# A change to a kernel

A Trainium2 kernel in raw Bass. Each change is traced through the code before it is run; then its result is given, and at the end why.

## The inputs

From the reference program:

~~~python
kernel_name = 'mk_vit_tower_d1_tok_img2048_r4_cd74d9'
~~~

The reference program's inputs, by name, type and shape:

~~~text
x: float32 [16, 256, 64, 2]
L0_tok_log_dt: float32 [256]
L0_tok_B_ri: float32 [256, 64, 2]
L0_tok_inv_A_real: float32 [256, 64]
L0_tok_A_imag: float32 [256, 64]
L0_attn_w_qkv: float32 [512, 1536]
L0_attn_b_qkv: float32 [1536]
L0_attn_pool_q: float32 [4, 512]
L0_attn_w_lm_qkv: float32 [512, 1536]
L0_attn_b_lm_qkv: float32 [1536]
L0_attn_w_lm_out: float32 [512, 512]
L0_attn_b_lm_out: float32 [512]
L0_attn_w_l2t_q: float32 [512, 512]
L0_attn_b_l2t_q: float32 [512]
L0_attn_w_l2t_out: float32 [512, 512]
L0_attn_b_l2t_out: float32 [512]
L0_attn_w_lm_kv: float32 [512, 1024]
L0_attn_b_lm_kv: float32 [1024]
L0_attn_w_out: float32 [512, 512]
L0_attn_b_out: float32 [512]
L0_attn_w_gate: float32 [512, 32]
L0_attn_b_gate: float32 [32]
L0_ffn_w_gate: float32 [2048, 512]
L0_ffn_w_up: float32 [2048, 512]
L0_ffn_w_down: float32 [512, 2048]
~~~

## The kernel

This version passes the check below. Parts that the changes do not touch are left out, as marked.

~~~python
import math
from contextlib import ExitStack, contextmanager
import concourse.bass as bass
import numpy as np
from concourse import mybir
ALU = mybir.AluOpType
ACT = mybir.ActivationFunctionType
AX = mybir.AxisListType
F32 = mybir.dt.float32
BF16 = mybir.dt.bfloat16
FP8 = mybir.dt.float8e4
U32 = mybir.dt.uint32
P = 128
BATCH = 16
# ... lines 15 to 17 left out
H = 32
# ... lines 19 to 24 left out
I = 2048
KC = D // P
# ... lines 27 to 69 left out
    def __init__(self, eng, sem, per=0, turn=None):
        self.eng, self.sem, self.per, self.turn, self.n = eng, sem, per, turn, 0
# ... lines 72 to 81 left out
class PerTile:
    def __init__(self, sem, per=1):
        self.sem, self.per = sem, per
    def credit(self, eng):
        eng.sem_inc(self.sem, 2 * self.per)
    def upto(self, t, j=None):
        return t * self.per + (2 * self.per + (self.per if j is None else j))
    def done(self, t, back):
        return t * self.per + (3 - back) * self.per
def tokenizer(nc, A, consts_d, h_d):
# ... lines 92 to 94 left out
    with ctx:
        def sb(name, shape, dt=F32):
            return ctx.enter_context(nc.sbuf_tensor(name, shape, dt))
        def sem(name):
            return nc.alloc_semaphore(name)
# ... lines 100 to 168 left out
        def _(act):
# ... lines 170 to 177 left out
            for ri in range(2):
                for a in range(2):
                    src = xin[:, a].rearrange("p c (n r) -> p c n r", r=2)[:, :, :, ri]
                    for e in range(2):
                        ins = act.activation(xdup[:, ri, a, :, e * NST:(e + 1) * NST], src, ACT.Copy)
                    ins.then_inc(s_xd, 1)
            for k in range(16):
                ri, q, a = k // 8, k % 4, (k % 8) // 4
                act.wait_ge(s_xtr, k + 1)
                act.activation(X[:, ri, a * P:(a + 1) * P, 4 * q:4 * q + 4],
                               ps[(k + 2) % 8][:].rearrange("p (q t) -> p t q", q=4), ACT.Copy).then_inc(s_ev, 1)
# ... lines 189 to 196 left out
            def phases(ch):
                if ch >= 2:
                    act.wait_ge(nf_ready, ch - 1)
                for t in range(CH):
                    ins = act.activation(ph[:, ch % 2, t], c("iota_a"), ACT.Copy,
                                         scale=par[:, 1, ch * CH + t:ch * CH + t + 1])
                ins.then_inc(ph_ready, 1)
            def tokens(ch):
# ... lines 205 to 207 left out
                for k in range(2):
                    ins = act.activation(hs[:, ch % 2, 8 * k:8 * k + 8], ps[ch % 2 * 2 + k][:].rearrange(
                        "p (t a) -> p t a", t=8), ACT.Copy)
# ... lines 211 to 224 left out
        def _(dve):
# ... lines 226 to 237 left out
            st.mark(dve.tensor_scalar(mz, zr, -1.0, 1.0, ALU.mult, ALU.add))
            st.mark(dve.tensor_scalar(pz, zr, 1.0, None, ALU.add))
# ... lines 240 to 243 left out
            st.mark(dve.tensor_tensor(dd, dd, zz, ALU.add))
            st.mark(dve.tensor_tensor(nn, nn, zz, ALU.add))
# ... lines 246 to 267 left out
            st(dve.tensor_tensor(gim, gim, t2, ALU.add))
# ... lines 269 to 276 left out
            for sel, turn in ((s1, 0.25), (s2, 0.5)):
                st(dve.tensor_scalar(t1, u, -2.0, turn, ALU.mult, ALU.add))
                st(dve.tensor_tensor(t1, t1, sel, ALU.mult))
                st(dve.tensor_tensor(u, u, t1, ALU.add))
            st(dve.tensor_scalar(t1, zi, 0.0, None, ALU.is_lt))
            st(dve.tensor_scalar(t1, t1, -2.0, 1.0, ALU.mult, ALU.add))
# ... lines 283 to 295 left out
            st(dve.tensor_scalar(c64[:, 2], par[:, 1], 64.0, ROUND, ALU.mult, ALU.add))
# ... lines 297 to 300 left out
            for w in range(2):
                st(dve.tensor_scalar(W[:, w], WB, c("off_w")[:, w:w + 1], ROUND, ALU.add, ALU.add))
# ... lines 303 to 318 left out
            st(dve.tensor_tensor(Pb[:, 0], Pb[:, 0], WA, ALU.add))
# ... lines 320 to 322 left out
            def fractions(ch):
# ... lines 324 to 326 left out
                st(dve.tensor_scalar(nf[:, ch % 2], ph[:, ch % 2], c("off_r"), ROUND, ALU.add, ALU.add))
# ... lines 328 to 330 left out
            for ch in range(NCH):
# ... lines 332 to 340 left out
                dve.tensor_tensor(L[:, u, 0], L[:, u, 0], L[:, u, 1], ALU.add).then_inc(l_ready, 1)
# ... lines 342 to 380 left out
class PoolAttention:
    def __init__(self, nc, ctx, name):
        def sb(n, shape, dt=F32):
            return ctx.enter_context(nc.sbuf_tensor(f"{name}_{n}", shape, dt))
        def count(n, per=1):
            return PerTile(nc.alloc_semaphore(f"{name}_{n}"), per)
# ... lines 387 to 392 left out
        self.zeroed = nc.alloc_semaphore(f"{name}_zeroed")
        self.scores = count("scores")
        self.max = count("max")
        self.exp = count("exp")
        self.prob = count("prob")
        self.ptp = count("ptp")
        self.ptc = count("ptc")
        self.sums = count("sums")
        self.read = count("read")
        self.lm = count("lm")
    def credits(self, pe, act, dve):
        for eng, counts in ((pe, (self.scores, self.ptp, self.sums)), (act, (self.exp, self.ptc)),
                            (dve, (self.max, self.prob, self.read, self.lm))):
            if eng is not None:
                for q in counts:
                    q.credit(eng)
# ... lines 409 to 426 left out
    def scalar_copy(self, act, t, bank):
        act.wait_ge(self.ptp.sem, self.ptp.upto(t))
        act.wait_ge(self.sums.sem, self.sums.done(t, 1))
        for b in range(2):
            ins = act.activation(self.pT[b * S:(b + 1) * S, b], bank[b * S:(b + 1) * S, P:2 * P], ACT.Copy)
# ... lines 432 to 438 left out
    def vector_pick(self, dve, t, bank, headm, out):
        dve.wait_ge(self.sums.sem, self.sums.upto(t))
        dve.wait_ge(self.lm.sem, self.lm.done(t, 1))
# ... lines 442 to 445 left out
        for b in range(2):
            ins = dve.tensor_reduce(out(b), self.lmx[:, :, b].rearrange("p c h m -> p c m h"), AX.X, ALU.add)
        ins.then_inc(self.lm.sem, 1)
def attention_local(nc, A, K, h_s, q_s, k_s, v_s, o_s):
    ctx = ExitStack()
    with ctx:
        def sb(name, shape, dt=F32):
            return ctx.enter_context(nc.sbuf_tensor("al_" + name, shape, dt))
        def sem(name):
            return nc.alloc_semaphore("al_" + name)
        def count(name, per=1):
            return PerTile(sem(name), per)
# ... lines 458 to 503 left out
        hx_in = [count(f"hx_in{u}", 16) for u in range(2)]
        st_r, xn_r, xt_p, xT_r, vg_a, vg_b, vs_r, v_r, tg_r = (count(n) for n in (
            "stc", "xnc", "xtp", "xTc", "vga", "vgb", "vsc", "vc", "tgc"))
        k_p, q_p, kr_r, qr_r, ks_r, qs_r = (count(n) for n in ("kp", "qp", "ropek", "ropeq", "ksum", "qsum"))
        qT_p, qT_r, kT_p, kT_r, kbd_r, pv_p, o_r = (count(n) for n in (
            "qTp", "qTc", "kTp", "kTc", "kbdc", "pvp", "oc"))
        s_p = count("sp", 4)
        mx_r = count("mxc")
        sub_r = count("sub", 2)
        exp_r = count("exp", 4)
        pt_p = count("ptp", 4)
        pt_a = count("pta", 4)
        bk_r, bq_r, bv_r = (count(n) for n in ("bias_k", "bias_q", "bias_v"))
        s_bits = sem("bits")
        v_out, qk_out, o_out = ([count(f"{n}_out{T}", per) for T in range(2)] for n, per in (
            ("v", 16), ("qk", 32), ("o", 16)))
        s_d = sem("s_d")
        s_dset = sem("s_dset")
        s_tick = sem("s_tick")
        wq_in, wx_r, wv_r, we_r = count("wq_in", 48), count("wx"), count("wv"), count("we")
        wq_r, wt_p, wt_r = count("wq", 3), count("wtp", 3), count("wtr", 3)
# ... lines 525 to 531 left out
        def weight_targets(n):
            return (K.wgT[:, :, bass.ds(n * P, P)], K.wuT[:, :, bass.ds(n * P, P)],
                    K.wdT[:, bass.ds((n // 4) * KC, KC), bass.ds((n % 4) * P, P)])
# ... lines 535 to 540 left out
        def _(sp):
            for q in (*hx_in, *v_out, *qk_out, *o_out):
                q.credit(sp)
# ... lines 544 to 562 left out
            wq_in.credit(sp)
            def weights(n):
                sp.wait_ge(wv_r.sem, wv_r.done(n, 1))
# ... lines 566 to 572 left out
            def element(i, last=False):
                for T in range(2):
                    t = i * 2 + T
                    row = lambda x: x[bass.ds(t, 1)].rearrange("a p d -> (a p) d")
                    sp.wait_ge(v_r.sem, v_r.upto(t))
                    sp.dma_start(row(v_s), v[:, T]).then_inc(v_out[T].sem, 16)
                    sp.wait_ge(kT_r.sem, kT_r.upto(t))
                    sp.dma_start(row(k_s), kT[:, T].rearrange("p c t -> p (c t)")).then_inc(qk_out[T].sem, 16)
                    sp.wait_ge(qT_r.sem, qT_r.upto(t))
                    sp.dma_start(row(q_s), qT[:, T].rearrange("p c t -> p (c t)")).then_inc(qk_out[T].sem, 16)
                    if last:
                        pass
                    elif T == 0:
                        weights(i + 1)
                    else:
                        for U in range(2):
                            sp.wait_ge(xn_r.sem, xn_r.upto(i * 2 + 4 + U))
                            tokens(i + 3, U)
                    sp.wait_ge(o_r.sem, o_r.upto(t))
                    sp.dma_start(row(o_s), o[:, T]).then_inc(o_out[T].sem, 16)
            with sp.Fori(0, BATCH - 1) as i:
                element(i)
            element(BATCH - 1, True)
# ... lines 596 to 601 left out
        def _(pool):
            pool.memset(vbd[:], 0.0).then_inc(s_pset, 1)
            pool.memset(att.pT[:], 0.0).then_inc(att.zeroed, 1)
            ks_r.credit(pool)
            qs_r.credit(pool)
            def rope_sums(t):
                for part, ready, free, out in ((1, kr_r, kT_p, ks_r), (0, qr_r, qT_p, qs_r)):
                    pool.wait_ge(ready.sem, ready.upto(t))
                    pool.wait_ge(free.sem, free.done(t, 1))
                    heads = slice(part * H, (part + 1) * H)
                    pool.tensor_tensor(qk[:, part * D:(part + 1) * D].rearrange("p (h d) -> p h d", d=DH), r1[:, heads],
                                       r2[:, heads], ALU.add).then_inc(out.sem, 1)
# ... lines 614 to 619 left out
            def rounded(n, units, ls):
                pool.wait_ge(we_r.sem, we_r.upto(n))
                for u in units:
                    ls(pool.tensor_tensor(qv[:, u], qv[:, u], qe[:, u], ALU.add))
# ... lines 624 to 627 left out
            wv_r.credit(pool)
            wq_r.credit(pool)
            scaled(0)
            rope_sums(0)
            def element(i, last=False):
                ls = Steps(pool, s_pw, 6, i)
                for T in range(2):
                    pool.wait_ge(s_p.sem, s_p.upto(i * 2 + T))
                    rounded(i, (range(2), range(2, 3))[T], ls)
                    if last and T == 1:
                        continue
                    rope_sums(i * 2 + T + 1)
                    if T == 1:
                        scaled(i + 1)
                ls.end()
            with pool.Fori(0, BATCH - 1) as i:
                element(i)
            element(BATCH - 1, True)
        @block.scalar
        def _(act):
            for q in (xn_r, xT_r, vs_r, v_r, tg_r, qT_r, kT_r, kbd_r, exp_r, pt_a, wt_r, bk_r, bq_r, bv_r):
                q.credit(act)
# ... lines 650 to 652 left out
            def turned(t, T):
                act.wait_ge(xt_p.sem, xt_p.upto(t))
                act.activation(xT[:, T].rearrange("p c t -> p (c t)"), ps[:, 6], ACT.Copy).then_inc(xT_r.sem, 1)
            def normalised(t, T):
                act.wait_ge(xt_p.sem, xt_p.done(t, 2))
                act.activation(xn[:, T], hx[:, T], ACT.Identity, bias=nmr[:, T:T + 1], scale=y1[:, T:T + 1]
                               ).then_inc(xn_r.sem, 1)
            def values(t, i, T):
                act.wait_ge(vg_a.sem, vg_a.upto(t))
                act.wait_ge(v_out[T].sem, v_out[T].done(i, 1))
                act.activation(v[:, T, 0:half], ps[:, 2, 0:half], ACT.Copy)
                act.wait_ge(qr_r.sem, qr_r.done(t, 1))
                act.activation(tg[:], ps[:, 2, half:half + H], ACT.Tanh, scale=0.5).then_inc(tg_r.sem, 1)
                act.wait_ge(vg_b.sem, vg_b.upto(t))
                act.activation(v[:, T, half:], ps[:, 3, 0:half], ACT.Copy).then_inc(vs_r.sem, 1)
            def paired_values(t, T):
                act.wait_ge(vs_r.sem, vs_r.upto(t))
                vx = v[:, T].rearrange("p (c g r d) -> p g c r d", c=KC, g=4, r=2)
                for b in range(2):
                    for r in range(2):
                        ins = act.activation(vbd[r * S:(r + 1) * S, T, b, :, :, r, 0:DH],
                                             vx[b * S:(b + 1) * S, :, :, r], ACT.Copy)
                ins.then_inc(v_r.sem, 1)
            def weights_out(i, u, bank):
                act.wait_ge(wt_p.sem, wt_p.upto(i, u + 1))
                act.activation(weight_targets(i)[u], (ps[:, bank] if u == 1 else half_bank(bank)).rearrange(
                    "p (k r) -> p k r", k=KC), ACT.Copy
                               ).then_inc(wt_r.sem, 1)
            def key_bias():
                act.activation(ps[:, 5], bias_rows[:, D:2 * D], ACT.Copy).then_inc(bk_r.sem, 1)
            def query_bias():
                act.activation(ps[:, 4], bias_rows[:, 0:D], ACT.Copy).then_inc(bq_r.sem, 1)
            def value_bias():
                act.activation(ps[:, 2, 0:half + H], bias_rows[:, 2 * D:gate0 + H], ACT.Copy)
                act.activation(ps[:, 3, 0:half], bias_rows[:, gate0 + H:], ACT.Copy).then_inc(bv_r.sem, 1)
            act.wait_ge(s_bits, 1)
# ... lines 689 to 703 left out
            def element(i, last=False):
                for T in range(2):
# ... lines 706 to 708 left out
                    act.wait_ge(qk_out[T].sem, qk_out[T].done(i, 1))
                    act.activation(kT[:, T].rearrange("p c t -> p (c t)"), ps[:, 5], ACT.Copy).then_inc(kT_r.sem, 1)
                    act.wait_ge(s_p.sem, s_p.done(t, 1))
                    for r in range(2):
                        ins = act.activation(kbd[:, :, :, r].rearrange("p c b s -> p (c b) s"),
                                             ps[:, 5].rearrange("p (c s) -> p c s", s=S), ACT.Copy,
# ... lines 715 to 717 left out
                    act.activation(qT[:, T].rearrange("p c t -> p (c t)"), ps[:, 4], ACT.Copy).then_inc(qT_r.sem, 1)
# ... lines 719 to 743 left out
                    act.wait_ge(pt_p.sem, pt_p.done(t, 1))
# ... lines 745 to 750 left out
                    for g in range(4):
                        act.wait_ge(pt_p.sem, pt_p.upto(t, g + 1))
                        act.activation(pT[:, g], ps[:, g], ACT.Copy).then_inc(pt_a.sem, 1)
# ... lines 754 to 757 left out
            with act.Fori(0, BATCH - 1) as i:
                element(i)
            element(BATCH - 1, True)
        @block.vector
        def _(dve):
            st = Steps(dve, s_dset)
            st.mark(dve.tensor_copy(caus[:], c("causal")[:, None, :].to_broadcast([P, 8, S])))
            for q in (st_r, kr_r, qr_r, mx_r, sub_r, o_r):
                q.credit(dve)
            att.credits(None, None, dve)
            def statistics(n, ls):
                dve.wait_ge(xn_r.sem, xn_r.done(n * 2 + 1, 2))
# ... lines 770 to 778 left out
            def rope(t, T, part):
                proj, ready, free = ((q_p, qr_r, qs_r), (k_p, kr_r, ks_r))[part]
                dve.wait_ge(proj.sem, proj.upto(t))
                dve.wait_ge(free.sem, free.done(t, 1))
# ... lines 783 to 791 left out
            def gates(t, i, T):
                dve.wait_ge(tg_r.sem, tg_r.upto(t))
                dve.wait_ge(o_out[T].sem, o_out[T].done(i, 1))
                dve.tensor_scalar(omg[:, T], tg[:], -0.5, 0.5, ALU.mult, ALU.add)
                dve.tensor_scalar(o[:, T, D:], tg[:], 0.5, 0.5, ALU.mult, ALU.add)
            def exponents(n, ls):
                dve.wait_ge(wq_in.sem, wq_in.upto(n))
                dve.wait_ge(wq_r.sem, wq_r.done(n, 1))
# ... lines 800 to 809 left out
            wx_r.credit(dve)
            we_r.credit(dve)
# ... lines 812 to 827 left out
            def element(i, last=False):
                ls = Steps(dve, s_d, 32, i)
                for T in range(2):
# ... lines 831 to 841 left out
                    dve.wait_ge(pt_p.sem, pt_p.done(t, 1))
                    for g in range(2):
                        dve.tensor_tensor(p[:, g].rearrange("p (h s) -> p h s", s=S),
                                          ps[:, g].rearrange("p (h s) -> p h s", s=S),
                                          mx[:, 8 * g:8 * g + 8, None].to_broadcast([P, 8, S]), ALU.add
# ... lines 847 to 876 left out
            with dve.Fori(0, BATCH - 1) as i:
                element(i)
            element(BATCH - 1, True)
        @block.tensor
        def _(pe):
            for q in (xt_p, vg_a, vg_b, k_p, q_p, qT_p, kT_p, s_p, pt_p, pv_p, wt_p):
                q.credit(pe)
            att.credits(pe, None, None)
            pe.wait_ge(s_dset, 1)
            def turned_in(out, x, k):
                return pe.matmul(out, x, ident, start=(k == 0), stop=True, is_transpose=True, skip_group_check=True)
# ... lines 888 to 892 left out
            def project(out, T, cols):
                for k in range(KC):
                    ins = pe.matmul(out, xT[:, T, k], w[:, k, cols], start=False, stop=True, skip_group_check=True)
# ... lines 896 to 901 left out
            def weights(i, u, bank):
                pe.wait_ge(wq_r.sem, wq_r.upto(i, u + 1))
                for k in range(KC):
                    if u == 1:
                        ins = turned_in(ps[:, bank, k * P:(k + 1) * P], qu[:, k * P:(k + 1) * P], k)
                    else:
                        ins = pe.transpose(half_bank(bank)[:, k * P:(k + 1) * P], qq[u][:, k * P:(k + 1) * P],
                                           K.identb[:])
                ins.then_inc(wt_p.sem, 1)
            for bank in (2, 3, 5, 4):
                ins = pe.matmul(ps[:, bank], K.identb[:], caus[:].rearrange("p h s -> p (h s)"), start=True, stop=True)
            ins.then_inc(s_bits, 1)
# ... lines 914 to 924 left out
            def element(i, last=False):
                for T in range(2):
# ... lines 927 to 939 left out
                    pe.wait_ge(att.read.sem, att.read.done(t, 1))
# ... lines 941 to 947 left out
                    pe.wait_ge(o_r.sem, o_r.done(t, 1))
                    for g in range(4):
                        if g == 2 and more:
                            pe.wait_ge(vs_r.sem, vs_r.upto(t + 1))
                        pe.matmul(ps[:, g], K.identb[:], caus[:].rearrange("p h s -> p (h s)"),
                                  start=True, stop=False, skip_group_check=True)
                    pe.wait_ge(kbd_r.sem, kbd_r.upto(t))
                    for k in range(KC):
                        for b in range(2):
                            for g in range(4):
                                rows = slice(32 * g, 32 * g + 32)
                                ins = pe.matmul(ps[b * S:(b + 1) * S, g, k * P:(k + 1) * P],
                                                qT[rows, T, k, b * S:(b + 1) * S],
                                                kbd[rows, k, b].rearrange("p r s -> p (r s)"),
                                                start=False, stop=True, skip_group_check=True)
                    ins.then_inc(s_p.sem, 4)
                    pe.wait_ge(wt_r.sem, wt_r.upto(i, 1) if T else wt_r.done(i, 1))
# ... lines 965 to 993 left out
            with pe.Fori(0, BATCH - 1) as i:
                element(i)
            element(BATCH - 1, True)
def landmark_attention(nc, A, K, L):
    ctx = ExitStack()
    with ctx:
        def sb(name, shape, dt=F32):
            return ctx.enter_context(nc.sbuf_tensor("la_" + name, shape, dt))
        def sem(name):
            return nc.alloc_semaphore("la_" + name)
# ... lines 1004 to 1036 left out
        def _(act):
# ... lines 1038 to 1041 left out
            for n in range(4):
# ... lines 1043 to 1045 left out
                for g in (0, 2):
                    act.wait_ge(s_pt, 4 * n + g + 1)
                    act.activation(pT[:, n % 2, g], ps[:, 4 * (n % 2) + g], ACT.Copy).then_inc(s_pta, 1)
            for R in range(2):
                act.wait_ge(s_lot, R + 1)
                act.activation(loT[:, :, R * P:(R + 1) * P], ps[:, R].rearrange("p (c t) -> p c t", c=KC), ACT.Copy
                               ).then_inc(s_lotc, 1)
        @block.vector
        def _(dve):
# ... lines 1055 to 1065 left out
            for R in range(2):
                dve.wait_ge(s_v_p, R + 1)
                dve.tensor_tensor(v[:, R, :, 0:DH], ps[:, R].rearrange("p (h d) -> p h d", d=DH),
                                  bv[:].rearrange("p (h d) -> p h d", d=DH), ALU.add).then_inc(s_v, 1)
            for n in range(4):
                R, hf, u = n // 2, n % 2, n % 2
# ... lines 1072 to 1088 left out
                for g in range(4):
                    ins = dve.tensor_tensor(
                        lo[:, R].rearrange("p (c g r d) -> p g c r d", c=KC, g=4, r=2)[:, g, 2 * hf:2 * hf + 2],
# ... lines 1092 to 1094 left out
            for m in range(KC):
                dve.wait_ge(s_op, m + 1)
                dve.scalar_tensor_tensor(K.lmfT[:, m], ps[:, 4 + m, 0:ROWS], bo[:, m:m + 1], K.lmfT[:, m],
                                         ALU.add, ALU.add).then_inc(s_lm, 1)
            for m in range(KC):
                dve.wait_ge(s_qp, m + 1)
                dve.tensor_scalar(K.l2qT[:, :, m], ps[:, m, 0:ROWS].rearrange("p (i r) -> p i r", r=NL), bq[:, m:m + 1],
                                  SCALE, ALU.add, ALU.mult).then_inc(s_q, 1)
        @block.tensor
        def _(pe):
# ... lines 1105 to 1119 left out
            def scores(n):
                R, hf, u = n // 2, n % 2, n % 2
                if n >= 2:
                    pe.wait_ge(s_lo, n - 1)
                for g in range(4):
                    pe.matmul(ps[:, 4 * u + g], K.identb[:], mask[:].rearrange("p a k -> p (a k)"), start=True,
                              stop=False, skip_group_check=True)
                for j in range(2):
                    for g in range(4):
                        rows = slice(32 * g, 32 * g + 32)
                        cc = 2 * hf + j
                        ins = pe.matmul(ps[:, 4 * u + g, j * 256:(j + 1) * 256], qkT[rows, cc, R * P:(R + 1) * P],
                                        kbd[rows, cc, R].rearrange("p r k -> p (r k)"), start=False, stop=True,
                                        skip_group_check=True)
                ins.then_inc(s_s, 1)
            scores(0)
            for n in range(4):
                R, hf, u = n // 2, n % 2, n % 2
# ... lines 1138 to 1146 left out
                for g in range(4):
                    for k in range(4):
                        h = 8 * (2 * hf + k // 2) + 2 * g + k % 2
# ... lines 1150 to 1171 left out
def landmarks_from_tokens(nc, K, k_s, v_s):
    ctx = ExitStack()
    with ctx:
        def sb(name, shape, dt=F32):
            return ctx.enter_context(nc.sbuf_tensor("lt_" + name, shape, dt))
        def sem(name):
            return nc.alloc_semaphore("lt_" + name)
# ... lines 1179 to 1209 left out
        def _(act):
# ... lines 1211 to 1220 left out
            def copy(i):
# ... lines 1222 to 1225 left out
                for b in range(2):
                    ins = act.activation(pT[b * S:(b + 1) * S, u, :, b],
                                         trans_b(u)[b * S:(b + 1) * S, 0:2 * P].rearrange("p (t n) -> p t n", t=2),
                                         ACT.Copy)
# ... lines 1230 to 1236 left out
        def _(dve):
# ... lines 1238 to 1258 left out
            def pick(i):
# ... lines 1260 to 1268 left out
                dve.tensor_reduce(K.roT[:, :, i * NL:(i + 1) * NL],
                                  lmx[:].rearrange("p (c y) m h -> p c (y m) h", c=KC), AX.X, ALU.add
# ... lines 1271 to 1325 left out
def landmark_keys(nc, A, K, gv_s):
    ctx = ExitStack()
    with ctx:
        def sb(name, shape, dt=F32):
            return ctx.enter_context(nc.sbuf_tensor("lk_" + name, shape, dt))
        def sem(name):
            return nc.alloc_semaphore("lk_" + name)
# ... lines 1333 to 1350 left out
        def _(dve):
            dve.wait_ge(s_w, 80)
            for m in range(KC):
                dve.wait_ge(s_op, m + 1)
                dve.scalar_tensor_tensor(K.lmfT[:, m], ps[:, m, 0:ROWS], bo[:, m:m + 1], K.lmfT[:, m],
                                         ALU.add, ALU.add).then_inc(s_lm, 1)
            for m in range(KC):
                dve.wait_ge(s_kp, m + 1)
                dve.tensor_scalar(K.gkT[:, m], ps[:, 4 + m, 0:ROWS], bk[:, m:m + 1], SCALE, ALU.add, ALU.mult)
            for R in range(2):
                dve.wait_ge(s_vp, R + 1)
                dve.tensor_tensor(gv[:, R], ps[:, R], bv[:], ALU.add).then_inc(s_v, 1)
# ... lines 1363 to 1382 left out
def block_exponents(eng, st, x, ebits, inv, back, inv_offset, back_offset):
# ... lines 1384 to 1387 left out
    st.mark(eng.tensor_scalar(inv.bitcast(U32), ebits, -1.0, float((254 + inv_offset) << 23), ALU.mult, ALU.add))
    st(eng.tensor_scalar(back, ebits.bitcast(F32), 2.0 ** back_offset, None, ALU.mult))
RSQRT_SEED = 0x5F3759DF
def rsqrt_steps(dve, st, var, ve, y, t):
    st(dve.tensor_scalar(ve, var, EPS_LN, None, ALU.add))
    st(dve.tensor_scalar(t.bitcast(U32), ve.bitcast(U32), 1, None, ALU.logical_shift_right))
    st(dve.tensor_scalar(y.bitcast(U32), t.bitcast(U32), -1.0, float(RSQRT_SEED), ALU.mult, ALU.add))
    for _ in range(3):
        st(dve.tensor_tensor(t, y, y, ALU.mult))
        st(dve.scalar_tensor_tensor(t, t, -0.5, ve, ALU.mult, ALU.mult))
        st(dve.scalar_tensor_tensor(y, t, 1.5, y, ALU.add, ALU.mult))
def attention_global(nc, A, K, h_s, q_s, o_s, gv_s, h1_s):
    ctx = ExitStack()
    with ctx:
        def sb(name, shape, dt=F32):
            return ctx.enter_context(nc.sbuf_tensor("ag_" + name, shape, dt))
        def sem(name):
            return nc.alloc_semaphore("ag_" + name)
# ... lines 1406 to 1414 left out
        qT, gate, o, h = sb("qT", [P, 2, KC, P]), sb("gate", [P, 2, H]), sb("o", [P, 2, D]), sb("h", [P, 2, D])
        mx, sm, sg = sb("mx", [P, 2 * H]), sb("sm", [P, 2 * H]), sb("sg", [P, 2 * H])
        p, pT = sb("p", [P, 2, D]), sb("pT", [P, 2, KC, P])
        a, a2, aT = sb("a", [P, 2, D]), sb("a2", [P, 2, D]), sb("aT", [P, 2, KC, P])
        h1 = sb("h1", [P, 2, D])
# ... lines 1420 to 1427 left out
        s_w, s_wl, s_b3, s_set, s_d = (sem(n) for n in ("w_in", "wl", "b3s", "set", "d"))
        q_in, o_in, h_in, g_in, gv_in, h1_out = (sem(n) for n in ("q_in", "o_in", "h_in", "g_in", "gv_in", "h1_out"))
        gbk_r, gbd_r, s_p, sub_r, exp_r, sg_r, pt_p, pt_r, pv_p, a2_r, a_r, at_p, at_r = (sem(n) for n in (
# ... lines 1431 to 1440 left out
        def _(sp):
# ... lines 1442 to 1452 left out
            def gates(i):
                if i:
                    sp.wait_ge(sg_r, i)
                sp.dma_start(gate[:], rows_of(o_s, i)[:, :, D:]).then_inc(g_in, 16)
# ... lines 1457 to 1460 left out
            def residual(i):
                if i:
                    sp.wait_ge(h1_t, 2 * i)
                sp.dma_start(h[:], h_s[:, i].rearrange("(b p) d -> p b d", p=P)).then_inc(h_in, 16)
            def store(i):
                sp.wait_ge(h1_t, 2 * i + 2)
                sp.dma_start(rows_of(h1_s, i), h1[:]).then_inc(h1_out, 16)
# ... lines 1468 to 1471 left out
            residual(0)
# ... lines 1473 to 1475 left out
            for j in range(-3, BATCH):
# ... lines 1477 to 1480 left out
                if some(j):
                    store(j)
                if 0 < j + 1 < BATCH:
                    residual(j + 1)
# ... lines 1485 to 1489 left out
        def _(pool):
# ... lines 1491 to 1495 left out
            def gated_sum(i):
# ... lines 1497 to 1500 left out
                pool.tensor_tensor(a[:], a2[:], o[:], ALU.add).then_inc(a_r, 1)
# ... lines 1502 to 1507 left out
        def _(act):
            def keys(i):
                if i:
                    act.wait_ge(s_p, i)
                for n in range(8):
                    ins = act.activation(gkbd[:, :, n], K.gkT[:, :, i * NL:(i + 1) * NL], ACT.Copy,
                                         scale=c("headm")[:, n:n + 1])
                ins.then_inc(gbk_r, 1)
            def values(i):
# ... lines 1517 to 1520 left out
                for n in range(8):
                    ins = act.activation(gvbd[:, :, n], rows[:, :, n], ACT.Copy, scale=c("headm")[:, n:n + 1])
# ... lines 1523 to 1526 left out
            def probs(i):
# ... lines 1528 to 1530 left out
                act.activation(pT[:].rearrange("p b c t -> p b (c t)"), ps[:, 2:4], ACT.Copy).then_inc(pt_r, 1)
            def rows(i):
# ... lines 1533 to 1535 left out
                act.activation(aT[:].rearrange("p b c t -> p b (c t)"), ps[:, 4:6], ACT.Copy).then_inc(at_r, 1)
            def normalised(i):
# ... lines 1538 to 1540 left out
                for T in range(2):
                    ins = act.activation(xn[:, T], h1[:, T], ACT.Identity, bias=nmr[:, T:T + 1], scale=y[:, T:T + 1])
                ins.then_inc(xn_r, 1)
            def quantized(i):
                act.wait_ge(xt_p, i + 1)
                for T in range(2):
                    ins = act.activation(K.xqT[:, :, (i * 2 + T) * P:(i * 2 + T + 1) * P],
                                         psx[:, T * KC:(T + 1) * KC], ACT.Copy)
# ... lines 1549 to 1567 left out
        def _(dve):
# ... lines 1569 to 1576 left out
            ls = Steps(dve, s_d)
# ... lines 1578 to 1588 left out
            def sums(i):
                dve.wait_ge(exp_r, i + 1)
                ls(dve.tensor_reduce(sm[:], p[:].rearrange("p b (h l) -> p (b h) l", l=NL), AX.X, ALU.add))
# ... lines 1592 to 1596 left out
                dve.tensor_tensor(sg[:], sm[:], gate[:].rearrange("p b h -> p (b h)"), ALU.mult).then_inc(sg_r, 1)
            def gated(i):
                dve.wait_ge(sg_r, i + 1)
# ... lines 1600 to 1602 left out
                dve.tensor_tensor(a2[:].rearrange("p b (h d) -> p (b h) d", d=DH),
                                  ps[:, 4:6].rearrange("p b (h d) -> p (b h) d", d=DH),
                                  sg[:, :, None].to_broadcast([P, 2 * H, DH]), ALU.mult).then_inc(a2_r, 1)
            def residual(i, T):
                dve.wait_ge(op_p, 2 * i + T + 1)
                if T == 0:
                    dve.wait_ge(h_in, 16 * (i + 1))
                    if i:
                        dve.wait_ge(h1_out, 16 * i)
                        dve.wait_ge(xn_r, i)
                dve.tensor_tensor(h1[:, T], ps[:, op_bank[T]], h[:, T], ALU.add).then_inc(h1_t, 1)
                dve.wait_ge(h1_t, 2 * i + T + 1)
                ls.mark(dve.bn_stats(bn[:, T], h1[:, T]))
# ... lines 1616 to 1635 left out
            for j in range(-3, BATCH + 1):
# ... lines 1637 to 1640 left out
                if some(j):
                    residual(j, 0)
                if some(j - 1):
                    quantized(j - 1)
                if some(j):
                    residual(j, 1)
# ... lines 1647 to 1652 left out
        def _(pe):
# ... lines 1654 to 1666 left out
                for k in range(KC):
                    ins = pe.matmul(out, aT[:, T, k], w[:, k], start=False, stop=(k == KC - 1))
                ins.then_inc(op_p, 1)
            def turned(src, bank, out):
                for T in range(2):
                    for k in range(KC):
                        ins = pe.transpose(ps[:, bank + T, k * P:(k + 1) * P], src[:, T, k * P:(k + 1) * P], ident)
                ins.then_inc(out, 1)
            def rows(i):
                pe.wait_ge(a_r, i + 1)
                turned(a, 4, at_p)
            def probs(i):
                pe.wait_ge(exp_r, i + 1)
                if i:
                    pe.wait_ge(pt_r, i)
                if i > 1:
                    pe.wait_ge(h1_t, 2 * i - 2)
                turned(p, 2, pt_p)
            def scores(i):
                pe.wait_ge(q_in, 16 * (i + 1))
                pe.wait_ge(gbk_r, i + 1)
                if i:
                    pe.wait_ge(sub_r, i)
                for T in range(2):
                    pe.matmul(ps[:, T], K.identb[:], gmask[:, T].rearrange("p h l -> p (h l)"), start=True,
                              stop=False, skip_group_check=True)
                    for k in range(KC):
                        ins = pe.matmul(ps[:, T, k * P:(k + 1) * P], qT[:, T, k],
                                        gkbd[:, k].rearrange("p h l -> p (h l)"), start=False, stop=True,
                                        skip_group_check=True)
                ins.then_inc(s_p, 1)
            def quantized(i):
                pe.wait_ge(xq_r, i + 1)
                if i:
                    pe.wait_ge(xt_r, i)
                for T in range(2):
                    for k in range(KC):
                        ins = pe.transpose(psx[:, T * KC + k], xq[:, T, k * P:(k + 1) * P], K.identb[:])
                ins.then_inc(xt_p, 1)
            def sums(i):
                pe.wait_ge(pt_r, i + 1)
                pe.wait_ge(gbd_r, i + 1)
                if i:
                    pe.wait_ge(at_r, i)
                for T in range(2):
                    for k in range(KC):
                        ins = pe.matmul(ps[:, 4 + T, k * P:(k + 1) * P], pT[:, T, k],
                                        gvbd[:, k].rearrange("p h d -> p (h d)"), start=True, stop=True)
                ins.then_inc(pv_p, 1)
            for j in range(-3, BATCH + 1):
                if some(j):
                    project(j, 0)
                    project(j, 1)
                if some(j + 1):
                    rows(j + 1)
                if some(j + 2):
                    probs(j + 2)
                if some(j + 3):
                    scores(j + 3)
                if some(j - 1):
                    quantized(j - 1)
                if some(j + 2):
                    sums(j + 2)
def ffn(nc, K, h1_s, out):
    ctx = ExitStack()
    with ctx:
        def sb(name, shape, dt=F32):
            return ctx.enter_context(nc.sbuf_tensor("ff_" + name, shape, dt))
        def count(name, per=1):
            return PerTile(nc.alloc_semaphore("ff_" + name), per)
        W2 = 2 * D
        NB = W2 // QB
        sg, z, zv = sb("sg", [P, 2, W2]), sb("z", [P, 2, W2]), sb("zv", [P, W2])
        z8 = sb("z8", [P, 2, W2], FP8)
        zq = sb("zq", [P, 2, W2], BF16)
        eb, inv, back = sb("eb", [P, NB], U32), sb("inv", [P, NB]), sb("back", [P, 2, NB])
        zT = sb("zT", [P, 2, 2 * KC, P], BF16)
        h1, y = sb("h1", [P, 2, D]), sb("y", [P, 2, D])
        gate = ctx.enter_context(nc.psum_tensor("ff_gate", [P, 2, 512], F32))
        up = ctx.enter_context(nc.psum_tensor("ff_up", [P, 2, 512], F32))
# ... lines 1747 to 1756 stand in the diff
        @block.sync
        def _(sp):
# ... lines 1759 to 1765 stand in the diff
                sp.dma_start(out[bass.ds(i, 1), T * P:(T + 1) * P].rearrange("a p d -> (a p) d"), y[:, T]
                             ).then_inc(y_out[T].sem, 16)
            def turn(i, j):
                q, u = i * NU + j, j % 2
                sp.wait_ge(zq_r.sem, zq_r.upto(q))
                sp.wait_ge(dn_p.sem, dn_p.done(q, 2))
                sp.dma_start_transpose(zT[:, u], zq[:, u]).then_inc(zt_in[u].sem, 16)
            def element(i, first):
                turn(i, 0)
                residual(i * 2, 0)
                turn(i, 1)
                if not first:
                    store(i - 1, 1)
                residual(i * 2 + 1, 1)
                turn(i, 2)
                turn(i, 3)
                store(i, 0)
            element(0, True)
            for i in range(1, BATCH):
                element(i, False)
            store(BATCH - 1, 1)
            for q in y_out:
# ... lines 1788 to 1800 stand in the diff
            for i in range(BATCH):
                for j in range(NU):
                    q, u = i * NU + j, j % 2
                    pool.wait_ge(z8_r.sem, z8_r.upto(q))
                    pool.wait_ge(zt_in[u].sem, zt_in[u].done(i * 2 + j // 2, 1))
                    pool.sem_inc(s_tickp, 1)
                    pool.tensor_tensor(zq[:, u].rearrange("p (k s) -> p k s", s=QB),
                                       z8[:, u].rearrange("p (k s) -> p k s", s=QB),
                                       back[:, u, :, None].to_broadcast([P, NB, QB]), ALU.mult
# ... lines 1810 to 1822 stand in the diff
                dve.wait_ge(up_p.sem, up_p.upto(q))
                dve.wait_ge(sg_r.sem, sg_r.upto(q))
                dve.tensor_tensor(z[:, u], sg[:, u], up[:].rearrange("p b n -> p (b n)"), ALU.mult
                                  ).then_inc(z_r.sem, 1)
                dve.wait_ge(z_r.sem, z_r.upto(q))
                dve.wait_ge(zq_r.sem, zq_r.done(q, 2))
                block_exponents(dve, ls, b3_(z[:, u]), eb[:], inv[:], back[:, u], -4, 4)
                ls(dve.tensor_tensor(b3_(zv[:]), b3_(z[:, u]), inv[:, :, None].to_broadcast([P, NB, QB]),
                                     ALU.mult))
# ... lines 1832 to 1854 stand in the diff
                        ins = pe.matmul(bank[:, n], K.xqT[:, k, bass.ds(t * P, P)],
                                        wT[:, k, (2 * hf + n) * D:(2 * hf + n + 1) * D],
                                        start=(k == 0), stop=(k == KC - 1))
                ins.then_inc(done.sem, 1)
            def gates(q, t, hf):
                pe.wait_ge(sg_r.sem, sg_r.done(q, 1))
                project(gate, K.wgT, g_p, t, hf)
            def ups(q, t, hf):
                pe.wait_ge(z_r.sem, z_r.done(q, 1))
                project(up, K.wuT, up_p, t, hf)
            def down(i, j):
# ... lines 1866 to 1875 stand in the diff
                    q = i * NU + j
                    ahead = not last or j < NU - 2
                    t2, hf2 = i * 2 + (j + 2) // 2, j % 2
                    if ahead:
                        gates(q + 2, t2, hf2)
                        ups(q + 2, t2, hf2)
                    if j:
                        down(i, j - 1)
                    elif not first:
                        down(i - 1, NU - 1)
            for q in range(2):
                gates(q, 0, q)
                ups(q, 0, q)
            element(0, first=True)
            for i in range(1, BATCH - 1):
                element(i)
            element(BATCH - 1, last=True)
            down(BATCH - 1, NU - 1)
class Kept:
    def __init__(self, nc, ctx):
        self.cst = ctx.enter_context(nc.sbuf_tensor("cst", [P, NCONST], F32))
        self.identb = ctx.enter_context(nc.sbuf_tensor("identb", [P, P], BF16))
        self.eps = ctx.enter_context(nc.sbuf_tensor("eps", [P, 1], F32))
        self.lmfT = ctx.enter_context(nc.sbuf_tensor("lmfT", [P, KC, ROWS], F32))
        self.l2qT = ctx.enter_context(nc.sbuf_tensor("l2qT", [P, BATCH, KC, NL], F32))
        self.roT = ctx.enter_context(nc.sbuf_tensor("roT", [P, KC, ROWS], F32))
        self.gkT = ctx.enter_context(nc.sbuf_tensor("gkT", [P, KC, ROWS], F32))
        self.wgT = ctx.enter_context(nc.sbuf_tensor("wgT", [P, KC, I], BF16))
        self.wuT = ctx.enter_context(nc.sbuf_tensor("wuT", [P, KC, I], BF16))
        self.wdT = ctx.enter_context(nc.sbuf_tensor("wdT", [P, I // P, D], BF16))
        self.eps_ln = self.eps[:]
    def c(self, name):
        a, b = CAT[name]
        return self.cst[:, a:b]
def load_constants(nc, K, consts_d):
    with nc.semaphore("kc_in") as s_in, nc.semaphore("kc_set") as s_set, nc.Block() as block:
        @block.sync
        def _(sp):
            sp.dma_start(K.cst[:], consts_d).then_inc(s_in, 16)
        @block.vector
        def _(dve):
            dve.wait_ge(s_in, 16)
            dve.memset(K.eps[:], EPS_LN).then_inc(s_set, 1)
            dve.tensor_copy(K.identb[:], K.c("ident")).then_inc(s_set, 1)
@contextmanager
def phase(nc):
    before = nc.snapshot_sems()
    yield
    nc.clear_and_free_semaphores(nc.allocated_since(before))
    nc.all_engine_barrier()
def build(nc, A, consts_d, out):
    def scratch(name, shape, dt=F32):
        return nc.dram_tensor(name, shape, dt, kind="Internal").ap()
    NT = 2 * BATCH
    h_s = scratch("h_s", (TOK, BATCH, D))
    q_s, k_s, v_s = (scratch(n, (NT, P, D)) for n in ("q_s", "k_s", "v_s"))
    o_s = scratch("o_s", (NT, P, D + H))
    with ExitStack() as ctx:
        ctx.enter_context(nc.allow_non_contiguous_dma(reason="a few thousand scalars of parameters"))
        with phase(nc):
            tokenizer(nc, A, consts_d, h_s)
        K = Kept(nc, ctx)
        load_constants(nc, K, consts_d)
        with phase(nc):
            attention_local(nc, A, K, h_s, q_s, k_s, v_s, o_s)
        with phase(nc):
            landmark_attention(nc, A, K, None)
        with phase(nc):
            landmarks_from_tokens(nc, K, k_s, v_s)
        gv_s = scratch("gv_s", (ROWS, D))
        with phase(nc):
            landmark_keys(nc, A, K, gv_s)
        h1_s = scratch("h1_s", (NT, P, D))
        with nc.sbuf_tensor("xqT", [P, KC, NT * P], BF16) as K.xqT:
            with phase(nc):
                attention_global(nc, A, K, h_s, q_s, o_s, gv_s, h1_s)
            with phase(nc):
                ffn(nc, K, h1_s, out)
_INS = ['x', 'L0_tok_log_dt', 'L0_tok_B_ri', 'L0_tok_inv_A_real', 'L0_tok_A_imag', 'L0_attn_w_qkv',
        'L0_attn_b_qkv', 'L0_attn_pool_q', 'L0_attn_w_lm_qkv', 'L0_attn_b_lm_qkv', 'L0_attn_w_lm_out',
# ... lines 1956 to 1980 left out
~~~

## The check

Each version is built for the chip and then run in the instruction-level simulator with its race detector on. The run must end, and the outputs must be finite and agree with the reference within bounds. A version can fail by a data race, a semaphore race, a deadlock, NaN or inf, wrong values, a read of memory that it has not written, or a refusal by the build. The simulator fills memory that was never written with NaN and refuses most reads of bytes that still belong to an earlier tile. The race detector takes semaphore waits and drains, with what follows from them, as order. Queue order serves between TensorE's matmuls and transposes, except in the row-tile case below; on another engine it does not order a compute instruction's write after an earlier compute instruction's read, whatever the distance. It also counts as data races, when nothing orders them, two engines on one PSUM bank and 32-partition quadrant, reads included; two matmuls from different row tiles of one tiling mode into one bank and quadrant; and two Pool instructions in which different Q7 cores both read or both write the same 16 partitions, the cores being counted from each operand's start partition. A wait on an engine's compute instruction covers its earlier compute instructions. Most reads of SBUF or PSUM bytes last written under another tensor's name are refused, padding included.

## Change 1, to the kernel above

~~~diff
--- before.py
+++ after.py
@@ -1747,10 +1747,10 @@
         acc = ctx.enter_context(nc.psum_tensor("ff_acc", [P, 2, 512], F32))
         h1_in = [count(f"h1_in{T}", 16) for T in range(2)]
         y_out = [count(f"y_out{T}", 16) for T in range(2)]
-        g_p, up_p, sg_r, z_r, z8_r, zq_r, dn_p, y_r = (count(n) for n in (
-            "g", "u", "sg_r", "z_r", "z8r", "zqr", "dn", "yr"))
+        g_p, up_p, sg_r, z_r, z8_r, zq_r, dn_p, y_r, res_r = (count(n) for n in (
+            "g", "u", "sg_r", "z_r", "z8r", "zqr", "dn", "yr", "res"))
         zt_in = [count(f"zt_in{u}", 16) for u in range(2)]
-        s_d = nc.alloc_semaphore("ff_d")
+        s_d, s_bits = nc.alloc_semaphore("ff_d"), nc.alloc_semaphore("ff_bits")
         s_tick, s_tickp = (nc.alloc_semaphore(f"ff_tick{k}") for k in range(2))
         block = ctx.enter_context(nc.Block())
         NU = 4
@@ -1759,7 +1759,7 @@
             for q in (*h1_in, *y_out, *zt_in):
                 q.credit(sp)
             def residual(t, T):
-                sp.wait_ge(y_r.sem, y_r.done(t, 2))
+                sp.wait_ge(res_r.sem, res_r.done(t, 2))
                 sp.dma_start(h1[:, T], h1_s[bass.ds(t, 1)].rearrange("a p d -> (a p) d")).then_inc(h1_in[T].sem, 16)
             def store(i, T):
                 sp.wait_ge(y_r.sem, y_r.upto(i * 2 + T))
@@ -1788,13 +1788,36 @@
                 sp.wait_ge(q.sem, q.upto(BATCH - 1))
         @block.scalar
         def _(act):
-            sg_r.credit(act)
+            for q in (sg_r, y_r, res_r):
+                q.credit(act)
+            act.wait_ge(s_bits, 1)
+            def silu(i, j):
+                q, u = i * NU + j, j % 2
+                act.wait_ge(g_p.sem, g_p.upto(q))
+                act.wait_ge(z_r.sem, z_r.done(q, 2))
+                act.activation(sg[:, u], gate[:].rearrange("p b n -> p (b n)"), ACT.Silu).then_inc(sg_r.sem, 1)
+            def residual(i, T):
+                act.wait_ge(h1_in[T].sem, h1_in[T].upto(i))
+                act.wait_ge(y_r.sem, y_r.done(i * 2 + T, 2))
+                act.activation(acc[:, T], h1[:, T], ACT.Copy).then_inc(res_r.sem, 1)
+            def result(i, T):
+                t = i * 2 + T
+                act.wait_ge(dn_p.sem, dn_p.upto(t * 2 + 1))
+                act.wait_ge(y_out[T].sem, y_out[T].done(i, 1))
+                act.activation(y[:, T], acc[:, T], ACT.Copy).then_inc(y_r.sem, 1)
+            for T in range(2):
+                residual(0, T)
             for i in range(BATCH):
                 for j in range(NU):
-                    q, u = i * NU + j, j % 2
-                    act.wait_ge(g_p.sem, g_p.upto(q))
-                    act.wait_ge(z_r.sem, z_r.done(q, 2))
-                    act.activation(sg[:, u], gate[:].rearrange("p b n -> p (b n)"), ACT.Silu).then_inc(sg_r.sem, 1)
+                    silu(i, j)
+                    if j == 1 and i:
+                        result(i - 1, 1)
+                        residual(i, 1)
+                    if j == 3:
+                        result(i, 0)
+                        if i + 1 < BATCH:
+                            residual(i + 1, 0)
+            result(BATCH - 1, 1)
         @block.gpsimd
         def _(pool):
             zq_r.credit(pool)
@@ -1810,13 +1833,8 @@
                                        ).then_inc(zq_r.sem, 1)
         @block.vector
         def _(dve):
-            for q in (z_r, z8_r, y_r):
+            for q in (z_r, z8_r):
                 q.credit(dve)
-            def result(t, i, T):
-                dve.wait_ge(dn_p.sem, dn_p.upto(t * 2 + 1))
-                dve.wait_ge(h1_in[T].sem, h1_in[T].upto(i))
-                dve.wait_ge(y_out[T].sem, y_out[T].done(i, 1))
-                dve.tensor_tensor(y[:, T], acc[:, T], h1[:, T], ALU.add).then_inc(y_r.sem, 1)
             def unit(i, j, ls):
                 q, u = i * NU + j, j % 2
                 b3_ = lambda x: x.rearrange("p (k s) -> p k s", s=QB)
@@ -1832,23 +1850,20 @@
                 dve.sem_inc(s_tick, 1)
                 dve.tensor_scalar(z8[:, u], zv[:], 7.5 / 64, -7.5 / 64, ALU.min, ALU.max, saturate=False
                                   ).then_inc(z8_r.sem, 1)
-            def element(i, first):
+            def element(i):
                 ls = Steps(dve, s_d, NU * 6, i)
                 for j in range(NU):
                     unit(i, j, ls)
-                    if j == 1 and not first:
-                        result(i * 2 - 1, i - 1, 1)
-                    if j == 3:
-                        result(i * 2, i, 0)
                 ls.end()
-            element(0, True)
-            for i in range(1, BATCH):
-                element(i, False)
-            result(BATCH * 2 - 1, BATCH - 1, 1)
+            for i in range(BATCH):
+                element(i)
         @block.tensor
         def _(pe):
             for q in (g_p, up_p, dn_p):
                 q.credit(pe)
+            for T in range(2):
+                ins = pe.matmul(acc[:, T], K.identb[:], K.wdT[:, 0], start=True, stop=True)
+            ins.then_inc(s_bits, 1)
             def project(bank, wT, done, t, hf):
                 for n in range(2):
                     for k in range(KC):
@@ -1866,10 +1881,10 @@
                 q, u, T, hf = i * NU + j, j % 2, j // 2, j % 2
                 pe.wait_ge(zt_in[u].sem, zt_in[u].upto(i * 2 + T))
                 if hf == 0:
-                    pe.wait_ge(y_r.sem, y_r.done(i * 2 + T, 2))
+                    pe.wait_ge(res_r.sem, res_r.upto(i * 2 + T))
                 for k in range(2 * KC):
                     ins = pe.matmul(acc[:, T], zT[:, u, k], K.wdT[:, 2 * KC * hf + k],
-                                    start=(hf == 0 and k == 0), stop=(hf == 1 and k == 2 * KC - 1))
+                                    start=False, stop=True, skip_group_check=True)
                 ins.then_inc(dn_p.sem, 1)
             def element(i, first=False, last=False):
                 for j in range(NU):
~~~

### Trace

1. Hunks in order.
 - Setup: adds the count `res_r` (per 1) and the semaphore `s_bits`.
 - Sync: `residual` now waits on `res_r.done(t, 2)` instead of `y_r.done(t, 2)` before refilling `h1[:, T]`.
 - Scalar: credits `sg_r, y_r, res_r`; waits `s_bits`; gains `residual` (copies `h1[:, T]` into PSUM `acc[:, T]`) and `result` (copies `acc[:, T]` to `y[:, T]`), interleaved with `silu`.
 - Vector: loses `result` and the `y_r` credit, and its element loop becomes uniform.
 - Tensor: two opening matmuls into `acc[:, 0]` and `acc[:, 1]` with `start=True`, then an increment of `s_bits`.
 - Tensor `down`: waits `res_r.upto(i * 2 + T)`; all matmuls use `start=False`.

2. Counting rule. A count with per 1 is credited 2. `upto(t)` is t + 3 and `done(t, 2)` is t + 1. For `h1_in[T]` (per 16) the credit is 32 and `upto(0)` is 48, so one real DMA of 16 is needed. `credit` must come from exactly one engine: `y_r` moved from Vector to Scalar, `res_r` is new on Scalar, `sg_r` stays on Scalar, `h1_in`, `y_out` and `zt_in` stay on Sync, and `zq_r` stays on Pool. No count is credited twice or left uncredited.

3. Bits and seed. Does the seed written by Scalar survive the first `start=False` matmul? The Trainium skill's PSUM page says that Scalar writes leave `has_written` alone and that a matmul without `first_mm` adds where the bit is set. The opening matmuls have a [128, 128] stationary and a 512-column moving operand, `K.wdT[:, 0]`, so they fill a 2 KiB bank each and set every bit of both banks. No later `start=True` touches `acc`; `gate` and `up` are separate PSUM tensors of two whole banks each. The bits stay set, and the seed would be added. Both operands are BF16 and were written in earlier phases under the same `K` names: `identb` by `load_constants`, `wdT` through `weight_targets`. This closes.

4. Order of the opening matmuls against the first seed. `ins.then_inc(s_bits, 1)` sits on the second matmul, and matmuls complete in program order. Scalar has `act.wait_ge(s_bits, 1)` before any access to `acc`. This closes.

5. `acc` reuse. Can the seed overwrite data still being read? For `residual(1, 1)` t is 3, and `y_r.done(3, 2)` is 4. `y_r` reaches 4 after result tiles 0 and 1, so the read by `result(0, 1)` is complete. For `residual(1, 0)` the wait is 3, reached by result tile 0. The last, `residual(15, 1)`, waits for 32, which is tile 29. `y_r` increments run in tile order 0, 1, 2, and so on, because `result(i, 0)` comes at j = 3 and `result(i, 1)` at j = 1 of the next element. The matmuls wait for `res_r.upto`, and `result` waits for `dn_p.upto(t * 2 + 1)`. Bank accesses by the two engines are ordered.

6. `h1` and `y` reuse. Sync reloads `h1[:, T]` for t = 2 at `res_r` >= 3, meaning residual tile 0 has been copied. `result` waits `y_out[T].done(i, 1)` before rewriting `y[:, T]`, and `store` waits `y_r.upto`. These close. Fp32 output from Scalar into PSUM is legal.

7. Progress, starting with the first trip. Scalar's stream is now: the wait on `s_bits`, then `for T in range(2): residual(0, T)`, and only after that `silu(0, 0)`. `residual(0, 0)` begins with `act.wait_ge(h1_in[T].sem, h1_in[T].upto(i))`, that is `h1_in[0]` >= 48, with 32 from the credit. Who delivers the remaining 16, and when?

8. The only increment of `h1_in[0]` beyond the credit is the DMA in Sync's `residual`. Sync's `element(0, True)` runs `turn(i, 0)` first and `residual(i * 2, 0)` second. These lines are unchanged and contiguous with the printed `def` lines, and no call to `residual` precedes `element(0, True)`. `turn(0, 0)` opens with `sp.wait_ge(zq_r.sem, zq_r.upto(q))` at q = 0, so `zq_r` >= 3. Pool credits 2, so Pool's first `zq` product is needed.

9. Following that product back. Pool at q = 0 waits `z8_r.upto(0)` = 3, again one above the credit. Vector increments `z8_r` in `unit(0, 0)`, after `dve.wait_ge(sg_r.sem, sg_r.upto(q))`, that is `sg_r` >= 3. Scalar credits 2, and the third comes from the `ACT.Silu` in `silu(0, 0)`. That activation stands behind `residual(0, 0)` in Scalar's own in-order stream.

10. The cycle is therefore: Scalar `residual(0, 0)` waits for Sync's h1 load; Sync is at `turn(0, 0)` waiting for Pool; Pool waits for Vector's `z8`; Vector waits for `sg`; and `sg` needs Scalar past `residual(0, 0)`. Could the credits break it? Each link asks for exactly one more than its credit (48 against 32, and 3 against 2 three times), so none does. In the old version Scalar ran only silus, and the h1 wait sat in Vector's `result` after `unit(0, 3)`, by which time Sync's loads could be reached.

11. Tensor in that state. It issues the opening matmuls, `gates(0)` and `ups(0)`, and then `gates(1)` waits `sg_r.done(1, 1)` = 3, which never comes. `ups(0)` needs `z_r.done(0, 1)` = 2, met by credit. It stalls too and frees nobody.

12. A middle trip, for completeness. After `silu(i, 3)` and `result(i, 0)`, Scalar calls `residual(i + 1, 0)`, which needs the load that Sync issues after `turn(i + 1, 0)`. That turn needs `zq` of q = 4i + 4 and thus `silu(i + 1, 0)`, again behind the residual. The same cycle would recur at every element boundary. `residual(i, 1)` after `silu(i, 1)` is different: Sync's path to `residual(i * 2 + 1, 1)` passes `turn(i, 1)`, whose silu has already been issued, and `store(i - 1, 1)`, whose `result` precedes it. That one would progress.

13. `result(i, 0)` at j = 3: `down(i, 1)` on Tensor follows `gates` and `ups` of 4i + 4, which need only sg and z of 4i + 3, already issued or free to run. There is no second cycle here.

14. Could something fail before the stall? Up to it, only the opening matmuls, the q = 0 projections and the credits run. They touch separate banks and ordered data. The added operands are legal for their engines. The certain outcome on every schedule is the stall at the first `residual(0, 0)`; the data-order questions of steps 3 to 6 close. The forecast is a hang at the beginning of the ffn phase.

Verdict before the run: it deadlocks (chance of passing: 2 in 100).

### Result

The version deadlocked.

~~~text
DeadlockException: Deadlock detected!
simulate(): machine quiescent with 41 timeline(s) still parked — deadlock:
  core 0 I-10332: parked on SemWait { wait: SyncWait { sync_type: semaphore, id: 108, ant_name: Some("ff_sg_r"), wait_mode: sem_ge_imm, wait_value: Some(3), wait_reg: None }, receive_overhead_ns: 29 }
  core 0 I-10351:
~~~

## Trying a fix

Steps 7 to 12 found it: the message, cut after I-10351, shows a wait for `ff_sg_r` >= 3, the unit-0 silu. Scalar must issue each silu before the seed whose load follows that silu's turn; moving the Scalar calls leaves Sync alone and covers every element.

~~~diff
--- before.py
+++ after.py
@@ -1806,16 +1806,15 @@
                 act.wait_ge(y_out[T].sem, y_out[T].done(i, 1))
                 act.activation(y[:, T], acc[:, T], ACT.Copy).then_inc(y_r.sem, 1)
-            for T in range(2):
-                residual(0, T)
             for i in range(BATCH):
                 for j in range(NU):
                     silu(i, j)
-                    if j == 1 and i:
-                        result(i - 1, 1)
+                    if j == 0:
+                        residual(i, 0)
+                    if j == 1:
+                        if i:
+                            result(i - 1, 1)
                         residual(i, 1)
                     if j == 3:
                         result(i, 0)
-                        if i + 1 < BATCH:
-                            residual(i + 1, 0)
             result(BATCH - 1, 1)
         @block.gpsimd
~~~

`residual(i, 0)` now follows `silu(i, 0)`, which frees `turn(i, 0)` and the load. `residual(i, 1)` follows `silu(i, 1)`. Tensor needs the first seed only in `down(i, 0)`, behind `gates` of unit 4i + 3, so no cycle returns. `res_r` and `y_r` still rise in tile order, and each seed still waits for the old result. The remaining risk is a race or wrong value that the early stall hid, which looks small. Chance of passing: 90 in 100.

The patched version passed the check.

The run confirms that the new order of Scalar's calls ends without deadlock, race or wrong values; the patched version was not run on a chip. It cures the fault and keeps the seed and `result` on Scalar. It gives up seeding `acc[:, 0]` for the next element before that element's first silu. Issuing the loads earlier in Sync's `element` is another place to mend. No run tested the moves of `residual(i, 0)` and `residual(i, 1)` apart.

## Why change 1 failed

The rule comes from the code: every engine runs its waits in program order, so a wait must not stand ahead of an instruction that its own producer needs. Before the change the h1 wait stood in Vector's `result`, after `unit(0, 3)`, so the late load was harmless. A chip would hang too (not run); the Trainium skill's page on debugging hangs lists unsatisfiable semaphore waits as a cause.

The trace in hindsight. The forecast was right, for the real cause. Steps 7 to 10 decided it; step 11 gives a Tensor wait of 3 that fits the message as well as Vector's does. Step 12's recurrence at element boundaries was not reached in the failing version, but the code supports it: `residual(i + 1, 0)` precedes `silu(i + 1, 0)`. The patched version takes that order away too. Recounted: 48 against 32, 3 against 2 three times, `y_r` waits 3, 4 and 32. The doubts closed in steps 3 to 6, the PSUM seed above all, are supported by the patched version, which moves the calls of Scalar's `residual` but leaves its body, the opening matmuls and `down` alone.

To carry over. When a wait on a loaded buffer moves to the front of an engine that also feeds the producers upstream, check that the loading queue issues that load before any entry which waits, directly or through other engines, on this engine's later output, both at the first trip and at each loop boundary.
